# A change to a kernel

A Trainium2 kernel in raw Bass. Each change is traced through the code before it is run; then its result is given, and at the end why.

## The inputs

From the reference program:

~~~python
kernel_name = 'mk_xattn_ffn_d2_seqx_r4_66c015'
~~~

The reference program's inputs, by name, type and shape:

~~~text
x: float32 [2, 1024, 256]
ctx_768: float32 [2, 77, 192]
mask_BxS_bf1: bool [2, 1024]
mask_BxS2_bf1: bool [2, 77]
L0_xattn_Wq: float32 [256, 256]
L0_xattn_bq: float32 [256]
L0_xattn_Wkv: float32 [512, 192]
L0_xattn_bkv: float32 [512]
L0_xattn_Wo: float32 [256, 256]
L0_xattn_bo: float32 [256]
L0_ffn_Wg: float32 [8, 256]
L0_ffn_W1: float32 [8, 1024, 256]
L0_ffn_b1: float32 [8, 1024]
L0_ffn_Wo: float32 [256, 512]
L0_ffn_bo: float32 [256]
L1_xattn_Wq: float32 [256, 128]
L1_xattn_Wk: float32 [192, 128]
L1_xattn_Wv: float32 [192, 256]
L1_xattn_W_film_in: float32 [256, 512]
L1_xattn_b_film_in: float32 [512]
L1_xattn_W_film_out: float32 [256, 512]
L1_xattn_b_film_out: float32 [512]
L1_xattn_g_norm_in: float32 [256]
L1_xattn_b_norm_in: float32 [256]
L1_xattn_g_norm_out: float32 [256]
L1_xattn_b_norm_out: float32 [256]
L1_xattn_g_ffn: float32 [256]
L1_xattn_b_ffn: float32 [256]
L1_xattn_W1: float32 [256, 1024]
L1_xattn_b1: float32 [1024]
L1_xattn_W2: float32 [1024, 256]
L1_xattn_b2: float32 [256]
L1_xattn_log_dt: float32 [256]
L1_xattn_A_re: float32 [256, 64]
L1_xattn_A_im: float32 [256, 64]
L1_xattn_C_re: float32 [256, 64]
L1_xattn_C_im: float32 [256, 64]
L1_xattn_D_skip: float32 [256]
L1_xattn_mod_gate: float32 []
L1_ffn_w_gate: float32 [256, 8]
L1_ffn_w_expert: float32 [256, 256]
L1_ffn_b_expert: float32 [256]
~~~

## The kernel

This version passes the check below. Parts that the changes do not touch are left out, as marked.

~~~python
import math
from contextlib import ExitStack
import concourse.bass as bass
from concourse import mybir
P = 128
NB, L, D = 2, 1024, 256
NT, TB = NB * L // P, L // P
KD = D // P
BLK = 512
NBLK = NB * L // BLK
S2, DC = 77, 192
CC = DC // 2
H0, DH0 = 16, 16
HG = 8
GW = HG * S2
BW = GW // 2
NCH = 5
NE, HID0 = 8, 512
H1, DH1, TOPK = 4, 32, 32
SW = H1 * S2
NS = 64
R = 32
HID1 = 1024
CAP = 100.0
BIAS_ROW = 96
NSEL = 2
ST = (NSEL * NB * L + NE * (P - 1)) // P
FLOOR = -0.5 + 1.0 / 512
KCH, KPARTS = 4, 8
KOFF = 2
KW = 32
FREQ = (0, 2, 1, 3)
# ... lines 33 to 39 stand in the diff
BROWS = 2 * 32 + NE
HUGE = 1.0e30
TAKEN = -3.0e38
ROUND = 1.5 * 2.0 ** 23
EPS = 1e-5
F32 = mybir.dt.float32
# ... lines 46 to 50 left out
AX = mybir.AxisListType.X
# ... lines 52 to 55 left out
    def done(self, ins):
        self.n += 1
        ins.then_inc(self.sem, 1)
    def settle(self):
        self.eng.wait_ge(self.sem, self.n)
def build(nc, d, out, last="F"):
    ctx = ExitStack()
    with ctx:
        def sb(name, shape, dt=F32):
            return ctx.enter_context(nc.sbuf_tensor(name, shape, dt))
        def sem(name):
            return ctx.enter_context(nc.semaphore(name))
        stages = "ABCDEF"[:"ABCDEF".index(last) + 1]
        ps = ctx.enter_context(nc.psum_tensor("ps", [P, 8, BLK], F32))
        X = sb("X", [P, NT, D])
        ident = sb("ident", [P, P])
        ones = sb("ones", [P, P])
        tri = sb("tri", [P, P])
# ... lines 74 to 80 stand in the diff
        wq0, wo0 = sb("wq0", [P, KD, D]), sb("wo0", [P, KD, D])
        wk0, wv0 = sb("wk0", [CC, 2, D]), sb("wv0", [CC, 2, D])
        bias0 = sb("bias0", [P, 3, KD])
        ctxT = sb("ctxT", [CC, 2, NB * S2])
        wg0, wof = sb("wg0", [P, KD, NE]), sb("wof", [P, 4, D])
        wq1, wk1, wv1 = sb("wq1", [P, D]), sb("wk1", [CC, 2, P]), sb("wv1", [CC, 2, D])
        b1 = sb("b1", [P, HID1 // P])
        gb_ffn = sb("gb_ffn", [P, 2, KD])
        wx = sb("wx", [P, KD, D + NE])
        rows = sb("rows", [P, 9, D])
        BO0, BOF, GNI, BNI, GNO, BNO, B2, DSKIP, BEXP = range(9)
        mgate = sb("mgate", [P, 1])
        b1p = sb("b1p", [P, HID1 // P])
        tmask8, vmask8 = sb("tmask8", [P, NT], U8), sb("vmask8", [P, NB, S2], U8)
        bstat = sb("bstat", [P, TB + 2, 6])
        mv = sb("mv", [P, 3 * TB, 2])
        rstd = sb("rstd", [P, 3 * TB])
        arena = sb("arena", [P, ARENA])
        class Region:
            def __init__(self, at=0):
                self.at = at
            def take(self, *dims):
# ... lines 103 to 105 left out
                assert self.at <= ARENA, self.at
# ... lines 107 to 129 left out
        KT = rb.take(R, NS)
# ... lines 131 to 141 left out
        assert ra.at <= ARENA - KD * NE * 2 * HID0
        xg, xTg = rb.take(2, D), rb.take(2, KD, P)
        sig, gt, bof = rb.take(2, HID0), rb.take(2, HID0), rb.take(2, D)
# ... lines 145 to 149 left out
        ends8, te = rb.take(ST, NE), rb.take(ST)
        idw = [rb.take(ST) for _ in range(4)]
# ... lines 152 to 156 left out
        hieq, hival = (rtab.take(NSEL * NT * ST // 2).bitcast(F16).rearrange("p (c h) -> p c h", h=ST) for _ in range(2))
        assert rtab.at <= 2 * NB * GW
        lowhot = KT.rearrange("p a b -> p (a b)").bitcast(F16).rearrange("p (i j c) -> p i j c", j=4, c=P)
        assert rb.at <= at_C and at_C + 2 * KD * BLK <= ARENA - KD * NE * 2 * HID0
        cw = sb("cw", [P, NSEL + 1, NT])
        idsU, destU = sb("idsU", [P, ST], U32), sb("destU", [P, ST], U32)
        slotid = sb("slotid", [P, ST])
        teI = sb("teI", [P, ST], I32)
# ... lines 165 to 171 stand in the diff
        KS0n, KSCn = rk.take(D), rk.take(D)
        DF = rk.take(4, L)
        keep_k = rk.at
        kp = sb("kp", [P, 20, P])
# ... lines 176 to 180 left out
        rc = Region(keep_k)
        U, XIN = rc.take(NT, D), rc.take(NT, D)
# ... lines 183 to 188 stand in the diff
        kb1 = rc.take(NB, SW)
        vT1 = rc.take(KD, NB * S2)
        k1T = rc.take(NB * S2)
        maskrow = rc.take(SW).bitcast(BF16).rearrange("p (b n) -> p b n", b=NB)
        tmask = rc.take(NT)
        Sc, Rk, Ex = rc.take(2, SW), rc.take(2, SW), rc.take(2, SW)
        top, topx = rc.take(2, H1, TOPK), rc.take(2, H1, TOPK)
        smC = rc.take(2, 4, H1)
        a77 = rc.take(2, S2)
# ... lines 198 to 200 left out
        wfilm = Region(at_C).take(KD, 2, 2 * D)
        FX = Region(keep_kl).take(16, P)
        XS0 = Region(keep_kl + 2048).take(4, 2, 2, D)
        yg = [Region(at).take(NSEL, 4, HID0) for at in (0, keep_k + NT * D, keep_kl + 2048, 0)]
        G, GT = Region(keep_kl + 2048 + 4096).take(2, HID0), Region(keep_k + 12 * D).take(2, 4, P)
        SD = Region(keep_kl - (L // P) * D).take(2, 2, 2 * D)
        rd = Region(keep_c)
        YF0, FI = rd.take(4, 4, D), rd.take(16, P)
        assert rd.at <= keep_kl - (L // P) * D
# ... lines 210 to 214 left out
        hT = Region(keep_c).take(HID1 // P, BLK)
# ... lines 216 to 226 left out
        scr_k = nc.dram_tensor("scr_k", [L, D], F32, kind="Internal").ap()
# ... lines 228 to 243 left out
        def load(eng, dst, src, signal):
            eng.dma_start(dst, src).then_inc(s[signal], 16)
# ... lines 246 to 251 left out
        def stage_end(name, eng):
            ends[name] += 1
            eng.drain().then_inc(s["stage_end"], 1)
            eng.wait_ge(s["stage_end"], len(ENGINES) * ends[name])
        def ln_stats(v, own, src, n, at, signal, bs=0):
# ... lines 257 to 272 left out
        def chan(i, c):
            v = kp[:, i, :].rearrange("p (j c) -> p j c", j=2)[:, :, c * 16:(c + 1) * 16]
            return v.unsqueeze(3).broadcast_to([P, 2, 16, R])
        def bank(i, n=BLK):
            return ps[:, i, 0:n]
        @block.sync
        def _(sp):
            load(sp, wk0[:], chunked("wk0", 2), "wA_in")
            load(sp, wv0[:], chunked("wv0", 2), "wA_in")
            load(sp, bias0[:], d["bias0"].rearrange("p (a k) -> p a k", a=3), "wA_in")
            load(sp, ctxT[:], chunked("ctxT", 2), "wA_in")
            load(sp, X[:, 0:TB, :], d["x"].rearrange("b (t p) n -> p (b t) n", p=P)[:, 0:TB, :], "x_in0")
            load(sp, wq0[:], chunked("wq0", KD), "wA_in")
            load(sp, wo0[:], chunked("wo0", KD), "wA_in")
# ... lines 287 to 293 stand in the diff
            for i in range(3):
                load(sp, b1s[0][32 * i:32 * i + NE, :], d["b1e"], "b1_in")
            for i, name in enumerate(("L0_xattn_bo", "L0_ffn_bo", "L1_xattn_g_norm_in", "L1_xattn_b_norm_in",
                                      "L1_xattn_g_norm_out", "L1_xattn_b_norm_out", "L1_xattn_b2",
                                      "L1_xattn_D_skip", "L1_ffn_b_expert")):
                load(sp, rows[:, i, :], prow(name), "rows_in")
            load(sp, wg0[:], chunked("wg0", KD), "wB_in")
            load(sp, wof[:], chunked("wof", 4), "wB_in")
            load(sp, erow[:], d["c_erow"], "wB_in")
            load(sp, slotid[:], d["c_slot"], "wB_in")
            for e in range(NE):
                load(sp, w1all[:, :, e, :], d["w1t"][e].rearrange("(k p) n -> p k n", p=P), "w1all_in")
            load(sp, wq1[:], d["wq1"], "wC_in")
            load(sp, wk1[:], chunked("L1_xattn_Wk", 2), "wC_in")
            load(sp, wv1[:], chunked("L1_xattn_Wv", 2), "wC_in")
            load(sp, mgate[:], d["mod_gate"].broadcast_to([P, 1]), "wC_in")
            load(sp, tmask8[:], d["text_mask"], "wC_in")
            load(sp, vmask8[:].rearrange("p b k -> p (b k)"),
                 d["vision_mask"].rearrange("b k -> (b k)").rearrange("(o n) -> o n", o=1).broadcast_to([P, NB * S2]),
                 "wC_in")
            load(sp, b1[:], d["b1"], "wE_in")
            load(sp, gb_ffn[:], d["gb_ffn"].rearrange("p (a k) -> p a k", a=2), "wE_in")
            load(sp, wx[:], chunked("wx", KD), "wE_in")
            sp.wait_ge(s["b1r_ready"], 3)
            for i, name in enumerate(("k_are", "k_aim", "k_cre", "k_cim")):
                load(sp, kp[:, i, :], d[name], "kparam_in")
            for h in range(2):
                load(sp, kp[h * NS:(h + 1) * NS, 4, :],
                     d["L1_xattn_log_dt"][h * P:(h + 1) * P].rearrange("(o d) -> o d", o=1).broadcast_to([NS, P]),
# ... lines 323 to 330 left out
            stage_end("sync", sp)
            if "B" in stages:
                keep_z(NBLK - 1)
                if "C" in stages:
# ... lines 335 to 342 stand in the diff
                    for k in range(NSEL):
# ... lines 344 to 357 stand in the diff
                sp.wait_ge(s["sum_ready"], 4)
                load_gated(3)
                sp.wait_ge(s["k_out"], 64)
                load(sp, KL, scr_k.rearrange("(k p) n -> p k n", p=P), "k_in")
                load(sp, DF, d["c_dftf"].rearrange("(k p) n -> p k n", p=P), "dft_in")
                load(sp, FX, d["c_dftx"].rearrange("p (a b) -> p a b", b=P), "dfx_in")
                sp.wait_ge(s["ks_ps"], 8)
                load(sp, w1, chunked("L1_xattn_W1", KD), "w2_in")
                load(sp, w2, chunked("L1_xattn_W2", HID1 // P), "w2_in")
                stage_end("sync", sp)
            if "D" in stages:
                load(sp, FI, d["c_dfti"].rearrange("p (a b) -> p a b", b=P), "dfx_in")
            if "F" in stages:
                for t in range(NT):
                    sp.wait_ge(s["xF_ready"], t + 1)
                    sp.dma_start(out.rearrange("b (t p) n -> p (b t) n", p=P)[:, t, :], X[:, t, :]).then_inc(s["stored"], 16)
                sp.wait_ge(s["stored"], 16 * NT)
            else:
                if "E" in stages:
                    sp.wait_ge(s["xE_done"], NT)
                sp.dma_start(out.rearrange("b (t p) n -> p (b t) n", p=P), X[:]).then_inc(s["stored"], 16)
                sp.wait_ge(s["stored"], 16)
        @block.tensor
        def _(pe):
            def mm(o, l, r, first, final):
                return pe.matmul(o, l, r, start=first, stop=final)
            def spectrum(m, ri, at):
                side = SD[:, (ri + m // 2) % 2, :, :].rearrange("p j (k n) -> p j k n", k=2)
                for k in range(2):
                    ins = mm(bank(at), FX[:, (ri * 4 + m) * 2 + k, :], side[:, :, k, :], k == 0, k == 1)
# ... lines 388 to 464 left out
            pe.wait_ge(s["consts_in"], 16 * 9)
# ... lines 466 to 558 left out
            if "B" in stages:
# ... lines 560 to 570 left out
                mm(bank(5, NE), ones[:], cnt8, True, True).then_inc(s["cntB_ps"], 1)
# ... lines 572 to 597 left out
                for st in range(max(ST, KOFF + KCH * KPARTS + 2)):
                    if st < ST:
# ... lines 600 to 602 left out
                        if u >= 2:
                            pe.wait_ge(s["g_ready"], u - 1)
                        for half in range(2):
                            cols = slice(half * HID0, (half + 1) * HID0)
                            o = bank(2 * (u % 2) + half)
                            mm(o, picked[:, u:u + 1].broadcast_to([BROWS, P]), b1r[:, cols], True, False)
                            for k in range(KD):
                                ins = mm(o, xTg[:, u % 2, k, :],
                                         w1all[:, k, bass.ds(e, 1), cols].rearrange("p o n -> p (o n)"), False, k == KD - 1)
                        ins.then_inc(s["h_ps"], 1)
                        if u + 2 < ST:
                            turn_x(u + 2)
                    c, h = (st - KOFF) // KPARTS - 1, (st - KOFF) % KPARTS
                    if 0 <= c < KCH and h < 2:
                        pe.wait_ge(s["k_used"], 2 * (c + 1))
                        if 2 * c + h:
                            pe.wait_ge(s["k_sb"], 2 * c + h)
                        half_rows = slice(64 * h, 64 * h + 64)
                        for c16 in range(16):
                            for jj in range(2):
                                j, w = 2 * h + jj, jj * 16 + c16
                                o = ps[32 * j:32 * j + 32, 7, c16 * R:(c16 + 1) * R]
# ... lines 625 to 648 stand in the diff
                            .then_inc(s["prepC_ps"], 1)
                pe.wait_ge(s["prepC_sb"], 7)
                for T in range(NT + 1):
# ... lines 652 to 658 left out
                    if T:
                        n = T - 1
                        pe.wait_ge(s["sumT_sb"], n + 1)
                        if n >= 2:
                            pe.wait_ge(s["xB_done"], n - 1)
# ... lines 664 to 670 stand in the diff
                        pe.wait_ge(s["uT_sb"], n - 1)
                    for k in range(KD):
                        ins = pe.transpose(ps[:, n % 2, k * P:(k + 1) * P], U[:, n, k * P:(k + 1) * P], ident[:])
                    ins.then_inc(s["uT_ps"], 1)
                def scores(n):
# ... lines 676 to 682 stand in the diff
                turn_u(0)
                turn_u(1)
                scores(0)
                for step in range(NT + 1):
# ... lines 687 to 690 left out
                    if step >= 1:
# ... lines 692 to 694 left out
                            pe.wait_ge(s["AT_sb"], n)
                        pe.transpose(ps[0:S2, 4, 0:P], a77[:, n % 2, :], ident[:]).then_inc(s["AT_ps"], 1)
# ... lines 697 to 703 stand in the diff
                        for k in range(4):
                            ins = mm(bank(5), DF[:, k, m * P:(m + 1) * P],
# ... lines 706 to 716 left out
                    if step >= 1:
# ... lines 718 to 721 left out
                        mm(bank(6 + n % 2), AT[0:BIAS_ROW + 1, n * P:(n + 1) * P], VW[0:BIAS_ROW + 1, n // TB, 0, :], True, True)\
# ... lines 723 to 725 left out
                stage_end("tensor", pe)
# ... lines 727 to 832 left out
            if "F" in stages:
# ... lines 834 to 841 left out
                mm(bank(5, NT * NE), ones[:], ohf, True, True).then_inc(s["cum_ps"], 1)
        @block.scalar
        def _(a):
            own = Steps(a, s["own_a"])
            def copy(o, i):
                return a.activation(o, i, ACT.Copy)
# ... lines 848 to 864 left out
            def put_v(i):
                a.wait_ge(s["vk_ps"], i + 1)
                if i < 4:
                    copy(vk[:, i // 2, i % 2, 0:4, :].rearrange("p c n -> p (c n)"), bank(6)).then_inc(s["vk_sb"], 1)
# ... lines 869 to 871 left out
            def put_P(u):
# ... lines 873 to 876 left out
                copy(PT[:, g, 0:4, t * P:(t + 1) * P], bank(4).rearrange("p (c n) -> p c n", c=4)).then_inc(s["pt_sb"], 1)
                if t == 3:
                    copy(PT[0:FIFTH, g, 4, :], ps[0:FIFTH, 5, :]).then_inc(s["pt_sb"], 1)
            def put_o(j, g):
# ... lines 881 to 883 left out
                copy(OT[:, g, :], bank(6)).then_inc(s["oT_sb"], 1)
# ... lines 885 to 901 left out
            def put_lg(i, at):
                a.wait_ge(s["lgT_ps"], i + 1)
                copy(lgs[:, 4 * i:4 * i + 4, :].rearrange("p t e -> p (t e)"), bank(at, 4 * NE)).then_inc(s["lgs_sb"], 1)
# ... lines 905 to 953 left out
            if "B" in stages:
# ... lines 955 to 973 left out
                def put_x(u):
# ... lines 975 to 977 left out
                    copy(xTg[:, u % 2, :, :].rearrange("p k c -> p (k c)"), ps[:, 5 + u % 2, 0:D])\
# ... lines 979 to 981 left out
                for st in range(max(ST, KOFF + KCH * KPARTS + 2)):
                    if st < ST:
                        u = st
                        a.wait_ge(s["h_ps"], u + 1)
                        if u >= 2:
                            a.wait_ge(s["g_ready"], u - 1)
                        a.activation(sig[:, u % 2, :], bank(2 * (u % 2) + 1), ACT.Sigmoid).then_inc(s["sig_ready"], 1)
                        if u + 2 < ST:
                            put_x(u + 2)
                    c, part = (st - KOFF) // KPARTS, (st - KOFF) % KPARTS
                    if 1 <= c <= KCH and part < 2:
                        a.wait_ge(s["k_ps"], 2 * (c - 1) + part + 1)
                        rowsk = slice(64 * part, 64 * part + 64)
                        copy(KT[rowsk, :, (c - 1) * 16:c * 16].rearrange("p b c -> p c b"),
                             ps[rowsk, 7, :].rearrange("p (c b) -> p c b", b=R)).then_inc(s["k_sb"], 1)
                    if 0 <= c < KCH and part in (1, 2):
# ... lines 998 to 1001 left out
                            .then_inc(s["k_sin"], 1)
                    if 0 <= c < KCH and part == 3:
# ... lines 1004 to 1016 stand in the diff
                        copy(wqk[:, g, b, :], bank(4 + 2 * b + g, SW)).then_inc(s["prepC_sb"], 1)
                for T in range(NT):
# ... lines 1019 to 1021 left out
                    copy(GT[:, T % 2, :, :].rearrange("p f c -> p (f c)"), bank(4 + T % 2)).then_inc(s["sumT_sb"], 1)
                def put_uT(n):
# ... lines 1024 to 1026 left out
                    copy(uT[:, n % 2, :, :].rearrange("p k c -> p (k c)"), ps[:, n % 2, 0:D]).then_inc(s["uT_sb"], 1)
                def put_scores(n):
                    a.wait_ge(s["sC_ps"], n + 1)
                    a.activation(Sc[:, n % 2, :], bank(2 + n % 2, SW), ACT.Copy, scale=1.0 / math.sqrt(DH1))\
                        .then_inc(s["sC_read"], 1)
                def put_spectrum(i):
                    a.wait_ge(s["xf_ps"], i + 1)
                    copy(XS0[:, i // 2, i % 2, :, :].rearrange("p j n -> p (j n)"), bank(5)).then_inc(s["xf_sb"], 1)
# ... lines 1035 to 1037 left out
                for n in range(NT + 1):
                    if n < NT:
# ... lines 1040 to 1043 left out
                        for h in range(H1):
                            a.activation(Ex[:, n % 2, h * S2:(h + 1) * S2], Sc[:, n % 2, h * S2:(h + 1) * S2], ACT.Exp,
# ... lines 1046 to 1056 left out
                            a.activation(topx[:, n % 2, h, :], top[:, n % 2, h, :], ACT.Exp, bias=smC[:, n % 2, 3, h:h + 1],
                                         accum_out=smC[:, n % 2, 0, h:h + 1]).then_inc(s["ex_sum"], 1)
                    if n:
# ... lines 1060 to 1066 stand in the diff
                            copy((KS0r, KS0i)[T // 4][:, T % 4, :], ps[:, 5, 0:D]).then_inc(s["ks_sb"], 1)
                        elif T > TB:
                            put_spectrum(T - TB - 1)
# ... lines 1070 to 1072 left out
                        copy(filmS[:, T % 2, :], bank(6 + T % 2)).then_inc(s["film_sb"], 1)
                put_spectrum(7)
                stage_end("scalar", a)
            if "D" in stages:
                a.wait_ge(s["sd_ready"], 4)
                for i, (m, ri) in enumerate(S_ORDER):
                    a.wait_ge(s["xf_ps"], 8 + i + 1)
                    copy(XS1[:, m, ri, :, :].rearrange("p j n -> p (j n)"), bank(i % 4)).then_inc(s["xf_sb"], 1)
                def put_H(b):
                    for q in range(2):
# ... lines 1083 to 1085 left out
                        copy(Hs[:, q, :], bank(HG_BANK[b][2 * q])).then_inc(s["hs_sb"], 1)
                put_H(0)
            if "E" in stages:
                def put_xT(i):
                    for t in range(4):
# ... lines 1091 to 1093 left out
                        copy(xT[:, :, t * P:(t + 1) * P], ps[:, t % 2, 0:D].rearrange("p (k c) -> p k c", k=KD))\
                            .then_inc(s["xTE_sb"], 1)
                def put_zTF(i, tiles=range(4)):
                    for t in tiles:
# ... lines 1098 to 1100 left out
                        copy(zTF[:, :, t * P:(t + 1) * P], ps[:, 6, 0:D].rearrange("p (k c) -> p k c", k=KD))\
# ... lines 1102 to 1124 left out
        def _(p):
            own = Steps(p, s["own_p"])
            p.memset(b1s[0], 0.0).then_inc(s["b1_zero"], 1)
            own.done(p.memset(neghalf[:], -0.5))
# ... lines 1129 to 1135 stand in the diff
                r, m = rstd[:, at:at + 4], nmr[:, at:at + 4]
                p.wait_ge(s[stats], count)
                own.done(p.tensor_scalar(r, mv[:, at:at + 4, 1], EPS, None, ALU.add))
# ... lines 1139 to 1153 left out
            def bias_A(T):
                p.wait_ge(s["zA_ready"], T + 1)
                p.tensor_tensor(X[:, T, :], X[:, T, :], rows[:, BO0, :], ALU.add).then_inc(s["xbA"], 1)
            rstd_A(0)
            rstd_A(1)
            p.wait_ge(s["consts_in"], 16 * 9)
            p.wait_ge(s["kv_sb"], 4)
            for i, b in ((1, 0), (1, 1), (0, 1)):
                for g in range(2):
                    p.tensor_tensor((kblk, vblk)[i][:, g, b, :].rearrange("p (h k) -> p h k", h=HG),
                                    kvT[:, i, g, b * S2:(b + 1) * S2].unsqueeze(1).broadcast_to([P, HG, S2]),
                                    mask16[:].unsqueeze(2).broadcast_to([P, HG, S2]), ALU.mult).then_inc(s["vblk_ready"], 1)
            for S in range(NU + 1):
                if S:
# ... lines 1168 to 1170 left out
                    p.tensor_tensor(pv, pv, smA[:, u % PBUF, :].unsqueeze(2).broadcast_to([P, HG, S2]), ALU.mult)\
                        .then_inc(s["probs_norm"], 1)
                if S < NU:
# ... lines 1174 to 1176 left out
                    p.tensor_tensor(hsum[:, :, 0:H2], pv[:, :, 0:H2], pv[:, :, H2 + 1:S2], ALU.add).then_inc(s["half_ready"], 1)
# ... lines 1178 to 1193 left out
            if "B" in stages:
                rstd_B(2)
            stage_end("gpsimd", p)
            if "B" in stages:
                rstd_B(3)
                for r in range(NSEL):
                    half = slice(r * NT, r * NT + NT)
                    p.wait_ge(s["hieq_ready"], r + 1)
                    p.tensor_tensor(hival[:, half, :], hieq[:, half, :],
                                    idcol[:, half].unsqueeze(2).broadcast_to([P, NT, ST]), ALU.mult)\
# ... lines 1204 to 1206 left out
                for st in range(ST + SCAT):
                    if st < ST:
# ... lines 1209 to 1213 left out
                    if st >= SCAT:
                        u = st - SCAT
                        p.wait_ge(s["g_ready"], u + 1)
                        if u == 0:
# ... lines 1218 to 1231 stand in the diff
                        if c:
                            p.wait_ge(s["k_ps"], 2 * c)
                        for i, dst in enumerate((Pr, Qr)):
# ... lines 1235 to 1247 stand in the diff
                    r0, r1_ = rstd[:, 0:TB], rstd[:, TB * (b + 1):TB * (b + 2)]
                    own.done(p.tensor_tensor(r1_, r0, r0, ALU.mult))
# ... lines 1250 to 1258 left out
                p.tensor_tensor(KL[0:1, 0, :], KL[0:1, 0, :], rows[0:1, DSKIP, :], ALU.add).then_inc(s["maskC"], 1)
                for step in range(1, NT + 2):
                    if step == 3:
                        rstd_u(1)
                    if step <= NT:
# ... lines 1264 to 1272 left out
                        p.tensor_tensor(hE, hE, smC[:, n % 2, 2, :].unsqueeze(2).broadcast_to([P, H1, S2]), ALU.mult)\
# ... lines 1274 to 1287 left out
                    if step <= NT:
# ... lines 1289 to 1294 left out
                        p.tensor_tensor(X[:, n, :], X[:, n, :], rows[:, BNO, :], ALU.add).then_inc(s["xbE"], 1)
# ... lines 1296 to 1320 left out
        def _(v):
            own = Steps(v, s["own_v"])
            def tt(o, x, y, op):
                own.done(v.tensor_tensor(o, x, y, op))
            def ts(o, x, c1, c2, op0, op1=ALU.bypass):
                own.done(v.tensor_scalar(o, x, c1, c2, op0, op1) if c2 is not None else v.tensor_scalar(o, x, c1, None, op0))
# ... lines 1327 to 1354 left out
            def norm_A(j, tiles):
# ... lines 1356 to 1358 left out
                for t in tiles:
                    normalise(v, zA[:, t, :], X[:, 4 * j + t, :], 4 * (j % 2) + t).then_inc(s["zA_ready"], 1)
# ... lines 1361 to 1363 left out
            def norm_B(j, tiles):
# ... lines 1365 to 1367 left out
                for t in tiles:
                    n = 4 * j + t
                    normalise(v, zB[:, n, :], X[:, n, :], TB + n).then_inc(s["zB_ready"], 1)
            def add_A(j, pair):
                n = 4 * j + 2 * pair
                v.wait_ge(s["oA_ps"], 2 * j + pair + 1)
                v.wait_ge(s["xbA"], n + 2)
# ... lines 1375 to 1387 left out
            def spread(i, g, b):
                v.tensor_tensor((kblk, vblk)[i][:, g, b, :].rearrange("p (h k) -> p h k", h=HG),
                                kvT[:, i, g, b * S2:(b + 1) * S2].unsqueeze(1).broadcast_to([P, HG, S2]),
                                bc(mask16[:], S2), ALU.mult).then_inc(s["kblk_ready"], 1)
# ... lines 1392 to 1395 left out
            v.wait_ge(s["consts_in"], 16 * 9)
# ... lines 1397 to 1406 left out
            for u in range(NU):
# ... lines 1408 to 1414 left out
                v.tensor_tensor(Pb[:, u % PBUF, :].rearrange("p (c h k) -> p c h k", c=2, h=4), sv,
                                mxA[:, u % PBUF, :].rearrange("p (c h) -> p c h", c=2).unsqueeze(3)
                                .broadcast_to([P, 2, 4, S2]), ALU.subtract).then_inc(s["scores_read"], 1)
# ... lines 1418 to 1438 left out
            if "B" in stages:
# ... lines 1440 to 1562 left out
                for r in range(NSEL):
                    half = slice(r * NT, r * NT + NT)
                    v.tensor_tensor(hieq[:, half, :], iota[:, 0:ST].unsqueeze(1).broadcast_to([P, NT, ST]),
                                    bc(hicol[:, half], ST), ALU.is_equal).then_inc(s["hieq_ready"], 1)
# ... lines 1567 to 1597 left out
                ts(r1[7], r1[7], 1e-9, None, ALU.add)
# ... lines 1599 to 1607 left out
                def turns4(o, r):
                    ts(r, o, ROUND, -ROUND, ALU.add, ALU.add)
# ... lines 1610 to 1613 left out
                def quads(x):
                    return x.rearrange("p (j c k) -> p j c k", j=2, k=R)
                def flat(x):
                    return x.rearrange("p c k -> p (c k)")
                for st in range(max(ST, KOFF + KCH * KPARTS)):
                    if st < ST:
                        u = st
                        v.wait_ge(s["sig_ready"], u + 1)
# ... lines 1622 to 1627 stand in the diff
                    if st in (1, 4, 5):
                        more_coefficients((1, 4, 5).index(st))
                    if c < 0:
                        continue
                    if part < 2:
                        ang = tk[2 * part]
                        tts(quads(ang), chan(TURN, c), ramps[:, part, :].unsqueeze(1).unsqueeze(1).broadcast_to([P, 2, 16, R]), ALU.mult)
# ... lines 1635 to 1648 left out
                        tt(quads(flat(Pr)), quads(flat(Pr)), chan(16, c), ALU.mult)
                        tt(quads(flat(Pi)), quads(flat(Pi)), chan(16, c), ALU.mult)
                        own.settle()
# ... lines 1652 to 1661 stand in the diff
                ts(tmask, tmask8[:], 1.0 / H1, None, ALU.mult)
                v.wait_ge(s["prepC_sb"], 1)
                for b in range(NB):
                    v.tensor_tensor(kb1[:, b, :].rearrange("p (h k) -> p h k", h=H1),
                                    k1T[:, b * S2:(b + 1) * S2].unsqueeze(1).broadcast_to([P, H1, S2]),
                                    bc(mask32[:], S2), ALU.mult).then_inc(s["prepC_v"], 1)
                def sum_gated(T):
# ... lines 1669 to 1672 left out
                    ts(G[:, T % 2, :], yg[i][:, 0, t, :], cw[:, 0, T:T + 1], None, ALU.mult)
# ... lines 1674 to 1676 left out
                def stats_u(n):
                    v.wait_ge(s["xB_done"], n + 1)
                    own.done(v.bn_stats(bstat[:, n % TB, :], X[:, n, :]))
# ... lines 1680 to 1684 left out
                def norm_u(b, tiles):
                    v.wait_ge(s["k_out"], 64)
                    v.wait_ge(s["lnC_rstd"], b + 1)
# ... lines 1688 to 1703 stand in the diff
                                sc, sh = VW[r97, b, 0, 0:D], VW[r97, b, 0, D:2 * D]
                                tt(xn[r97, 0, :], sc, rows[r97, BNI, :], ALU.mult)
# ... lines 1706 to 1709 left out
                            v.nop().then_inc(s["prepC_v"], 1)
                film_rows()
                for T in range(NT + 2):
                    if T < NT:
                        sum_gated(T)
                    if T >= 2:
                        n = T - 2
                        v.wait_ge(s["oB_ps"], n + 1)
                        v.tensor_tensor(X[:, n, :], X[:, n, :], ps[:, 6 + n % 2, 0:D], ALU.add).then_inc(s["xB_done"], 1)
# ... lines 1719 to 1778 left out
            if "D" in stages:
# ... lines 1780 to 1820 left out
                def second_block_end(b, r):
                    x, Z = spectra(b), (YF0, YF1)[b][:, :, 2 + r, :]
                    ka, kb, kfirst = ((KS0r, KS0i, None), (KS0i, KS0r, KS0n))[r]
                    one = product(tmpD[:, 0], x(0, 1), ka, None)
# ... lines 1825 to 1868 left out
            if "E" in stages:
# ... lines 1870 to 1889 left out
                def norm_F(i):
# ... lines 1891 to 1893 left out
                    for t in range(4):
                        normalise(v, zF[:, i % 2, t, :], X[:, 4 * i + t, :], 4 + t).then_inc(s["zF_ready"], 1)
# ... lines 1896 to 1949 left out
            if "F" in stages:
# ... lines 1951 to 1981 left out
                for T in range(NT):
                    stt(X[:, T, :], yF[:, T, :], r16[:, 5, T:T + 1], X[:, T, :], ALU.mult, ALU.add).then_inc(s["xF_ready"], 1)
def mirrored(x):
    import numpy as np
    v = x.reshape((NB, TB // 2, 2, P) + x.shape[2:])
    return np.ascontiguousarray(np.stack([v[:, :, 0], v[:, :, 1, ::-1]], 2).reshape(x.shape))
def host_inputs(inp):
    import numpy as np
    A = {k: np.ascontiguousarray(np.asarray(x)) for k, x in inp.items()}
    o = {}
    o["x"] = mirrored(A["x"])
    p = np.arange(P)
    o["c_ident"] = np.eye(P, dtype=np.float32)
    o["c_tri"] = (p[:, None] <= p[None, :]).astype(np.float32)
# ... lines 1996 to 2002 stand in the diff
    t = np.arange(N // 2)[:, None].astype(np.int64)
    ang = 2 * np.pi * ((t * f) % N) / N
    fwd = np.concatenate([np.cos(ang), -np.sin(ang)], 1)
    fwd[:, N // 2] = 1.0 - 2.0 * (np.arange(N // 2) % 2)
    o["c_dftf"] = fwd.astype(np.float32)
    def half_step(t, m, ri):
        freq = 4 * p[None, :].astype(np.int64) + FREQ[m]
        a = np.pi * (((2 * t[:, None].astype(np.int64) + 1) * freq) % (2 * N)) / N
        w = (np.cos(a), -np.sin(a))[ri]
# ... lines 2012 to 2015 left out
    o["c_dftx"] = np.concatenate([half_step(ts_[k], m, ri) for ri in range(2) for m in range(4) for k in range(2)], 1)\
        .astype(np.float32)
    weight = np.full((4, 2, P), 2.0 / N)
    weight[0, :, 0] /= 2
    o["c_dfti"] = np.concatenate([half_step(ts_[q], m, ri).T * weight[m, ri][:, None]
                                  for q in range(2) for m in range(4) for ri in range(2)], 1).astype(np.float32)
# ... lines 2022 to 2024 left out
    def columns(*v):
        return np.concatenate([x.reshape(-1, P) for x in v]).T
    o["bias0"] = columns(A["L0_xattn_bq"], bkv[:, 0].reshape(D), bkv[:, 1].reshape(D))
    o["ctxT"] = A["ctx_768"].reshape(NB * S2, DC).T
# ... lines 2029 to 2062 left out
~~~

## The check

Each version is built for the chip and then run in the instruction-level simulator with its race detector on. The run must end, and the outputs must be finite and agree with the reference within bounds. A version can fail by a data race, a semaphore race, a deadlock, NaN or inf, wrong values, a read of memory that it has not written, or a refusal by the build. The simulator fills memory that was never written with NaN and refuses most reads of bytes that still belong to an earlier tile.

## Change 1, to the kernel above

~~~diff
--- before.py
+++ after.py
@@ -33,7 +33,7 @@
 XSLOT = (0, 1, 3, 2)
 HG_BANK = ((2, 3, 4, 5), (2, 3, 0, 1))
 S_ORDER = ((0, 0), (1, 0), (2, 1), (3, 1), (0, 1), (1, 1), (2, 0), (3, 0))
-ARENA = 37144
+ARENA = 37376
 LAG = 3
 PBUF, LATE = LAG + 1, LAG - 2
 SCAT = 4
@@ -74,7 +74,7 @@
         trib, onesb = sb("trib", [P, P], BF16), sb("onesb", [P, P], BF16)
         neghalf, negone = sb("neghalf", [P, 8]), sb("negone", [P, H1])
         mask16, mask32 = sb("mask16", [P, HG]), sb("mask32", [P, H1])
-        desc8 = sb("desc8", [P, 4, NE])
+        desc8 = sb("desc8", [P, 1, NE])
         ramps = sb("ramps", [P, 2, R])
         trir = sb("trir", [P, P])
         halfpi = sb("halfpi", [P, 1])
@@ -165,7 +165,7 @@
         b1r = sb("b1r", [BROWS, 2 * HID0], BF16)
         picked = sb("picked", [BROWS, ST], BF16)
         erow = sb("erow", [BROWS, 1])
-        onerow = sb("onerow", [1, P], BF16)
+        onerow = onesb[0:1, :]
         iota, pcol = sb("iota", [P, P]), sb("pcol", [P, 1])
         rk = Region()
         KS0r, KS0i, KSCr, KSCi = (rk.take(4, D) for _ in range(4))
@@ -183,6 +183,7 @@
         assert rc.at == at_C
         AT, VW = rc.take(NT * P), rc.take(NB, 2, 2 * D)
         keep_c = rc.at
+        assert keep_c <= ARENA - KD * NE * 2 * HID0
         uT = rc.take(2, KD, P)
         wqk = rc.take(KD, NB, SW)
         filmS = Region(rc.at).take(2, 2 * D)
@@ -287,7 +288,7 @@
             for dst, name in ((ident, "c_ident"), (tri, "c_tri"), (mask16, "c_mask16"), (mask32, "c_mask32"),
                               (trir, "c_trir"), (iota, "c_iota"), (pcol, "c_pcol")):
                 load(sp, dst[:], d[name], "consts_in")
-            load(sp, desc8[:], d["c_desc8"].rearrange("p (a b) -> p a b", a=4), "consts_in")
+            load(sp, desc8[:], d["c_desc8"].rearrange("p (a b) -> p a b", a=1), "consts_in")
             load(sp, ramps[:], d["c_ramps"].rearrange("p (a b) -> p a b", a=2), "consts_in")
             load(sp, X[:, TB:NT, :], d["x"].rearrange("b (t p) n -> p (b t) n", p=P)[:, TB:NT, :], "x_in1")
             sp.wait_ge(s["b1_zero"], 1)
@@ -335,8 +336,15 @@
                     sp.wait_ge(s["lgT_ps"], NBLK)
                     load(sp, wfilm[:, :, 0, :], chunked("L1_xattn_W_film_in", KD), "wfilm_in")
                     load(sp, wfilm[:, :, 1, :], chunked("L1_xattn_W_film_out", KD), "wfilm_in")
-                stage_end("sync", sp)
+                    sp.wait_ge(s["maskC"], 1)
+                    for b in range(NB):
+                        load(sp, VW[BIAS_ROW:BIAS_ROW + 1, b, :, :].rearrange("p a b -> p (a b)"), d["b_film"], "bfilm_in")
             if "C" in stages:
+                sp.wait_ge(s["k_sb"], 2 * KCH)
+                for j in range(4):
+                    sp.dma_start(scr_k.rearrange("(a b) n -> a b n", b=R)[:, :, j * NS:(j + 1) * NS],
+                                 KT[32 * j:32 * j + 32, :, :]).then_inc(s["k_out"], 16)
+                sp.wait_ge(s["xbA"], 2 * NT)
                 for i in range(2):
                     sp.wait_ge(s[f"gs{i}"], 16 * ((ST + 1 - i) // 2))
                 def load_gated(i):
@@ -344,14 +352,7 @@
                         rowsb = scr_g[(k * NT + 4 * i) * P:(k * NT + 4 * i + 4) * P, :]
                         load(sp, yg[i][:, k, :, :], rowsb.rearrange("(t p) n -> p t n", p=P), f"gy{i % 2}")
                 load_gated(0)
-                sp.wait_ge(s["prepC_v"], 1)
-                for b in range(NB):
-                    load(sp, VW[BIAS_ROW:BIAS_ROW + 1, b, :, :].rearrange("p a b -> p (a b)"), d["b_film"], "bfilm_in")
                 load_gated(1)
-                sp.wait_ge(s["k_sb"], 2 * KCH)
-                for j in range(4):
-                    sp.dma_start(scr_k.rearrange("(a b) n -> a b n", b=R)[:, :, j * NS:(j + 1) * NS],
-                                 KT[32 * j:32 * j + 32, :, :]).then_inc(s["k_out"], 16)
                 sp.wait_ge(s["gy0"], 32)
                 load_gated(2)
                 sp.wait_ge(s["gy1"], 32)
@@ -625,24 +626,25 @@
                                 mm(o, Pr[half_rows, w, :], Qr[half_rows, w, :], True, False)
                                 ins = mm(o, Pi[half_rows, w, :], Qi[half_rows, w, :], False, True)
                         ins.then_inc(s["k_ps"], 1)
-                stage_end("tensor", pe)
             if "C" in stages:
                 pe.wait_ge(s["wC_in"], 16 * 6)
                 for c in range(2):
-                    ins = mm(bank(0, NB * S2), wk1[:, c, :], ctxT[:, c, :], c == 0, c == 1)
+                    ins = mm(bank(4, NB * S2), wk1[:, c, :], ctxT[:, c, :], c == 0, c == 1)
                 ins.then_inc(s["prepC_ps"], 1)
                 for g in range(2):
                     for c in range(2):
-                        ins = mm(bank(1 + g, NB * S2), wv1[:, c, g * P:(g + 1) * P], ctxT[:, c, :], c == 0, c == 1)
+                        ins = mm(bank(5 + g, NB * S2), wv1[:, c, g * P:(g + 1) * P], ctxT[:, c, :], c == 0, c == 1)
                     ins.then_inc(s["prepC_ps"], 1)
                 pe.wait_ge(s["prepC_sb"], 3)
                 pe.wait_ge(s["wfilm_in"], 32)
+                pe.wait_ge(s["g_ready"], ST)
+                pe.wait_ge(s["k_sb"], 2 * KCH)
                 for b in range(NB):
                     for io in range(2):
                         for g in range(2):
-                            ins = mm(ps[0:S2, 2 * b + io, :], vT1[:, g, b * S2:(b + 1) * S2], wfilm[:, g, io, :], g == 0, g == 1)
+                            ins = mm(ps[0:S2, (2, 3, 0, 1)[2 * b + io], :], vT1[:, g, b * S2:(b + 1) * S2], wfilm[:, g, io, :], g == 0, g == 1)
                         ins.then_inc(s["prepC_ps"], 1)
-                pe.wait_ge(s["prepC_v"], 3)
+                pe.wait_ge(s["prepC_v"], 2)
                 for b in range(NB):
                     for g in range(2):
                         mm(bank(4 + 2 * b + g, SW), wq1[:, g * P:(g + 1) * P], kb1[:, b, :], True, True)\
@@ -664,7 +666,7 @@
                         for f in range(4):
                             ins = mm(ps[:, 6 + n % 2, 0:D], GT[:, n % 2, f, :], wof[:, f, :], f == 0, f == 3)
                         ins.then_inc(s["oB_ps"], 1)
-                pe.wait_ge(s["prepC_v"], 7)
+                pe.wait_ge(s["prepC_v"], 6)
                 def turn_u(n):
                     pe.wait_ge(s["u_ready"], n + 1)
                     if n >= 2:
@@ -676,7 +678,7 @@
                     pe.wait_ge(s["uT_sb"], n + 1)
                     if n >= 2:
                         pe.wait_ge(s["sC_read"], n - 1)
-                    mm(bank(2 + n % 2, SW), onerow[:], maskrow[0:1, n // TB, :], True, False)
+                    mm(bank(2 + n % 2, SW), onerow, maskrow[0:1, n // TB, :], True, False)
                     for k in range(KD):
                         ins = mm(bank(2 + n % 2, SW), uT[:, n % 2, k, :], wqk[:, k, n // TB, :], False, k == KD - 1)
                     ins.then_inc(s["sC_ps"], 1)
@@ -697,7 +699,7 @@
                     if 1 <= step <= 8:
                         m = step - 1
                         if m == 0:
-                            pe.wait_ge(s["maskC"], 3)
+                            pe.wait_ge(s["maskC"], 4)
                             pe.wait_ge(s["dft_in"], 16)
                         else:
                             pe.wait_ge(s["ks_done"], m)
@@ -1004,13 +1006,12 @@
                         a.wait_ge(s["kv_arg"], 2 * c + 2)
                         for mag in (Pr, Qr):
                             a.activation(mag, mag, ACT.Exp).then_inc(s["mag_ready"], 1)
-                stage_end("scalar", a)
             if "C" in stages:
                 a.wait_ge(s["prepC_ps"], 1)
-                copy(k1T[:, :], bank(0, NB * S2)).then_inc(s["prepC_sb"], 1)
+                copy(k1T[:, :], bank(4, NB * S2)).then_inc(s["prepC_sb"], 1)
                 for g in range(2):
                     a.wait_ge(s["prepC_ps"], 2 + g)
-                    copy(vT1[:, g, :], bank(1 + g, NB * S2)).then_inc(s["prepC_sb"], 1)
+                    copy(vT1[:, g, :], bank(5 + g, NB * S2)).then_inc(s["prepC_sb"], 1)
                 for b in range(NB):
                     for g in range(2):
                         a.wait_ge(s["prepC_ps"], 8 + 2 * b + g)
@@ -1060,7 +1061,7 @@
                         T = n - 1
                         a.wait_ge(s["AT_ps"], T + 1)
                         if T == 0:
-                            a.wait_ge(s["maskC"], 2)
+                            a.wait_ge(s["maskC"], 3)
                         copy(AT[0:S2, T * P:(T + 1) * P], ps[0:S2, 4, 0:P]).then_inc(s["AT_sb"], 1)
                         if T < TB:
                             a.wait_ge(s["ks_ps"], T + 1)
@@ -1129,7 +1130,6 @@
             own.done(p.memset(negone[:], -1.0))
             own.done(p.memset(ones[:], 1.0))
             own.done(p.memset(onesb[:], 1.0))
-            own.done(p.memset(onerow[:], 1.0))
             own.done(p.memset(halfpi[:], math.pi / 2))
             own.settle()
             def ln_shift(at, stats, count, signal):
@@ -1218,14 +1218,17 @@
                             p.wait_ge(s["te_ready"], 1)
                         p.indirect_dma_start(scr_g, bass.IndirectOffsetOnAxis(ap=destU[:, u:u + 1], axis=0),
                                              gt[:, u % 2, :], None).then_inc(s[f"gs{u % 2}"], 16)
+                    if st == 27 and "C" in stages:
+                        p.memset(VW[:], 0.0).then_inc(s["maskC"], 1)
                     if st >= SCAT and st % 2 == 0 and st < SCAT + 2 * NT:
                         T = (st - SCAT) // 2
-                        own.settle()
                         if T == 0:
                             p.wait_ge(s["cw_ready"], 1)
+                        else:
+                            p.wait_ge(s["xbA"], NT + T)
                         own.done(p.tensor_scalar(bof[:, T % 2, :], rows[:, BOF, :], cw[:, NSEL, T:T + 1], None, ALU.mult))
                         own.settle()
-                        own.done(p.tensor_tensor(X[:, T, :], X[:, T, :], bof[:, T % 2, :], ALU.add))
+                        p.tensor_tensor(X[:, T, :], X[:, T, :], bof[:, T % 2, :], ALU.add).then_inc(s["xbA"], 1)
                     c, part = (st - KOFF) // KPARTS, (st - KOFF) % KPARTS
                     if 0 <= c < KCH and part == 5:
                         p.wait_ge(s["kp_par"], 1)
@@ -1235,13 +1238,12 @@
                             p.tensor_tensor(dst.rearrange("p (j c) r -> p j c r", j=2), chan(6, c),
                                             ramps[:, i, :].unsqueeze(1).unsqueeze(1).broadcast_to([P, 2, 16, R]), ALU.mult)\
                                 .then_inc(s["kv_arg"], 1)
-                stage_end("gpsimd", p)
             if "C" in stages:
                 p.wait_ge(s["prepC_ps"], 7)
                 p.memset(AT[:, :], 0.0).then_inc(s["maskC"], 1)
-                p.wait_ge(s["maskC"], 1)
+                p.wait_ge(s["maskC"], 2)
                 p.memset(AT[BIAS_ROW:BIAS_ROW + 1, :], 1.0).then_inc(s["maskC"], 1)
-                p.wait_ge(s["maskC"], 2)
+                p.wait_ge(s["maskC"], 3)
                 def rstd_u(b):
                     ln_rstd(p, own, TB, 0, "lnC_stats", b + 1, "lnC_rstd")
                     p.wait_ge(s["lnC_rstd"], b + 1)
@@ -1622,6 +1624,14 @@
                         if u >= 2:
                             v.wait_ge(s[f"gs{u % 2}"], 16 * (u // 2))
                         v.tensor_tensor(gt[:, u % 2, :], bank(2 * (u % 2)), sig[:, u % 2, :], ALU.mult).then_inc(s["g_ready"], 1)
+                    if st == ST - 3 and "C" in stages:
+                        v.wait_ge(s["wC_in"], 16 * 6)
+                        v.wait_ge(s["bfilm_in"], 16 * NB)
+                        row = VW[BIAS_ROW:BIAS_ROW + 1, :, :, :]
+                        one = row[:, :, :, 0:D]
+                        ts(row, row, mgate[BIAS_ROW:BIAS_ROW + 1, 0:1], None, ALU.mult)
+                        own.settle()
+                        ts(one, one, 1.0, None, ALU.add)
                     c, part = (st - KOFF) // KPARTS, (st - KOFF) % KPARTS
                     if c >= KCH:
                         continue
@@ -1652,10 +1662,8 @@
                     elif part == 7:
                         tts(flat(Pr), flat(Pr), tk[0], ALU.subtract)
                         v.tensor_tensor(flat(Pi), flat(Pi), tk[1], ALU.add).then_inc(s["k_used"], 1)
-                stage_end("vector", v)
             if "C" in stages:
-                v.wait_ge(s["wC_in"], 16 * 6)
-                v.memset(VW[:], 0.0).then_inc(s["prepC_v"], 1)
+                v.wait_ge(s["prepC_ps"], 1)
                 for b in range(NB):
                     ts(maskrow[0:1, b, :].rearrange("p (h k) -> p h k", h=H1),
                        vmask8[0:1, b, :].unsqueeze(1).broadcast_to([1, H1, S2]), HUGE, -HUGE, ALU.mult, ALU.add)
@@ -1688,16 +1696,10 @@
                     for t in tiles:
                         normalise(v, U[:, b * TB + t, :], X[:, b * TB + t, :], t).then_inc(s["u_ready"], 1)
                 def film_rows():
-                    v.wait_ge(s["bfilm_in"], 16 * NB)
-                    row = VW[BIAS_ROW:BIAS_ROW + 1, :, :, :]
-                    one = row[:, :, :, 0:D]
-                    ts(row, row, mgate[BIAS_ROW:BIAS_ROW + 1, 0:1], None, ALU.mult)
-                    own.settle()
-                    ts(one, one, 1.0, None, ALU.add)
                     for b in range(NB):
                         for io in range(2):
                             v.wait_ge(s["prepC_ps"], 3 + 2 * b + io + 1)
-                            ts(VW[0:S2, b, io, :], ps[0:S2, 2 * b + io, :], mgate[0:S2, 0:1], None, ALU.mult)
+                            ts(VW[0:S2, b, io, :], ps[0:S2, (2, 3, 0, 1)[2 * b + io], :], mgate[0:S2, 0:1], None, ALU.mult)
                             own.settle()
                             if io == 0:
                                 r97 = slice(0, BIAS_ROW + 1)
@@ -1996,7 +1998,7 @@
     o["c_mask16"] = (p[:, None] // DH0 == np.arange(HG)[None, :]).astype(np.float32)
     o["c_mask32"] = (p[:, None] // DH1 == np.arange(H1)[None, :]).astype(np.float32)
     o["c_trir"] = np.ascontiguousarray(o["c_tri"].T)
-    o["c_desc8"] = np.tile(np.arange(NE, 0, -1, dtype=np.float32), (P, 4))
+    o["c_desc8"] = np.tile(np.arange(NE, 0, -1, dtype=np.float32), (P, 1))
     o["c_ramps"] = np.tile(np.concatenate([R * np.arange(R), np.arange(R)]).astype(np.float32), (P, 1))
     N = L
     f = np.concatenate([4 * p + r for r in FREQ])[None, :].astype(np.int64)
~~~

### Trace

1. The diff, in order.
- ARENA 37144→37376. `desc8` [P,4,NE]→[P,1,NE], with its load and host array. `onerow` becomes `onesb[0:1, :]`.
- A new assert on `keep_c`.
- Sync: waits `maskC` 1 and loads row 96 of VW in B; the KT store moves before the gated loads; a new wait `xbA` 2*NT.
- All five engines lose the B `stage_end`.
- PE: prep matmuls move to banks 4, 5, 6; film matmuls to (2,3,0,1), behind `g_ready` and `k_sb`. `prepC_v` waits drop by one, `maskC` waits rise by one.
- Scalar: banks follow; `maskC` 2→3.
- Gpsimd: VW memset at st 27; the bias adds signal `xbA`.
- Vector: the gate of row 96 moves to st == ST-3, and the C entry waits `prepC_ps` 1.

2. Layout. KS* take 4*4*256 = 4096, KS0n and KSCn 512, DF 4096, so keep_k = 8704. U and XIN add 8192, giving at_C = 16896. AT is 16896..18944 and VW 18944..20992, so keep_c = 20992. The limit is 37376 - 16384 = 20992, so the assert holds with equality. With the old ARENA the limit was 20760 and VW would have overlapped w1all. B's other buffers obey `rb.at <= at_C`, with 2*KD*BLK = 2048 more ending at 18944. VW is free during B as far as the printed asserts tell.

3. Space, in bytes per partition, before the change. X and constants through `halfpi`: 19428. Weights through `mgate` and `b1p`: 48544. Masks and statistics: 49242. Arena 148576: 197818. cw, ids, slotid, teI (ST = 5112//128 = 39): 198634. b1r, picked, erow, onerow: 201020. iota and pcol: 201536. kp 10240: 211776. The change adds 928 and frees 96 + 256, net 576, giving 212352. The Trainium skill's SBUF page leaves about 208 KiB = 212992 usable. That leaves about 450 for padding and for any tensors in lines left out. Tight, but nothing printed exceeds it.

4. `desc8` consumers are left out. Host shape (P,8) fits "p (a b)" with a=1. A consumer that needs four copies would be refused, but no printed line shows one.

5. `onerow`: bf16 ones on partition 0, stationary against `maskrow[0:1, ...]`, also bf16 on partition 0. `own.done(p.memset(onesb[:], 1.0))` writes it and the A barrier, which remains, orders it before scores. Closed.

6. Stage counts. Each of the five engines drops exactly one `stage_end`, and the target is 5*ends[name], so later barriers stay matched.

7. VW chain. Gpsimd at st 27 memsets VW, maskC = 1. Sync waits 1 and issues two DMAs to row 96, bfilm_in = 32. Vector at st 36 waits 32 and `wC_in` 96 (six loads, mgate among them), scales, settles, adds 1. Does this cycle? Gpsimd at st 27 needs `g_ready` 24, which vector gives at st 23; sync needs `zB_ready`, `lgT_ps` and maskC before the loads. No cycle. At st 36 c = 34//8 = 4, so `continue` follows. film_rows settles after its first write, before rows 0..96 are read.

8. maskC now counts VW 1, AT memset 2, AT row 3, KL 4, all from gpsimd. The waits are sync 1, gpsimd 2 and 3, scalar 3, PE 4. Each matches.

9. xbA. A's bias gives 16; the adds at st 4, 6, ..., 34 give 16 more. T=1 waits 17 and T=15 waits 31, each meaning that the preceding add is complete; so bof slot T%2 has been released by add T-2. T=0 has no predecessor on bof. Write-to-read of bof still has `own.settle()`. `add_A` waits at most 14+2 = 16 and is before the barrier. Sync's 32 is reached without needing anything sync does later.

10. PSUM without the barrier. Last x transposes: u=37 in bank 6, u=38 in bank 5. PE must have the copied xTg of u=38 before its last h matmul (the wait itself is in lines left out), so banks 5 and 6 are empty. Bank 4 has no printed use in the expert loop. Banks 0..3 are read by vector and scalar up to u=38; `g_ready` ST covers vector directly and scalar through `sig_ready`. Bank 7 is read by the K copies; `k_sb` 8 precedes the bank 4..7 wqk matmuls, and `prepC_sb` 3 covers banks 4..6. Film index 2*b+io maps identically in writer and reader.

11. prepC counts. prepC_ps: 1, 2, 3, film 4..7, wqk 8..11. prepC_v: kb1 1, 2, film nops 3..6. PE waits 2 and 6. Vector's kb1 needs only prepC_sb 1, so PE's wait is reachable.

12. w1all overlay (20992 up). Do C writes land while PE still reads weights? Scalar writes k1T after prepC_ps 1, and vector writes maskrow, tmask, kb1 after `v.wait_ge(s["prepC_ps"], 1)`. The Trainium skill's TensorE page states that matmuls complete in program order, so all expert matmuls have ended. Gpsimd's AT memset waits prepC_ps 7, after film has read wfilm in the same bytes.

13. Gated loads. yg[0] is 0..4096 and yg[1] 12800..16896, over B buffers. gs0 waits 16*20 and gs1 16*19, all 39 scatters, so gt, sig, xTg are done. `xbA` 32 frees bof. `k_sb` 8 means PE has read Pr, Pi, Qr, Qi, after vector's k_used. Could yg[0] overwrite KT while its store runs? The old order loaded yg[0] and yg[1] before that store was even issued, with KT full, so a correct earlier version requires KT to lie elsewhere. The same placement applies to GT at 11776..12800. U and DF still wait `k_out` 64. yg[2], above keep_kl, follows all scatters and so all w1all reads.

14. X between gpsimd's bias add and vector's `X + ps`: sync waits xbA 32 before any gy load, the gated sum needs gy0, and oB_ps follows from it. Ordered.

15. Weighing. No printed line shows a fault. The riskiest new access is the VW memset at st 27, closed by the assert at 20992 and, for its readers, by maskC 1 then bfilm_in 32. Remaining doubt is the byte margin and the unseen `desc8` consumer. The forecast is a pass.

Verdict before the run: it passes the check (chance of passing: 80 in 100).

### Result

The version passed the check. It also gave the right result on a Trainium2 chip.

## Why change 1 passed

A near version failed with a data race:

~~~text
RaceCondition: Single-core race (core 0)
WRITE(arena) without proper synchronization with prior op WRITE(arena) which is Pool instruction #154, but this WRITE is only synchronized with Pool instructions through #153.
Prior Instruction I-5829 :  PL Memset out=[dt.float32@arena_set+18944:[[37376, 128], [1, 2048]]] mode=Const constant=0  update:S[maskC]++1
Current Instruction I-7068 : DVE TensorCopy wait:S[lgT_ps]>=4 out=[dt.float32@arena_set+20680:[[37376, 128], [1, 32]]] in=[dt.float32@ps_set:[[4096, 128], [1, 32]]]  update:S[own_v]++1
~~~

From that version to this one:

~~~diff
--- before.py
+++ after.py
@@ -1197,6 +1197,4 @@
             if "B" in stages:
                 rstd_B(3)
-                if "C" in stages:
-                    p.memset(VW[:], 0.0).then_inc(s["maskC"], 1)
                 for r in range(NSEL):
                     half = slice(r * NT, r * NT + NT)
@@ -1221,4 +1219,6 @@
                         p.indirect_dma_start(scr_g, bass.IndirectOffsetOnAxis(ap=destU[:, u:u + 1], axis=0),
                                              gt[:, u % 2, :], None).then_inc(s[f"gs{u % 2}"], 16)
+                    if st == 27 and "C" in stages:
+                        p.memset(VW[:], 0.0).then_inc(s["maskC"], 1)
                     if st >= SCAT and st % 2 == 0 and st < SCAT + 2 * NT:
                         T = (st - SCAT) // 2
@@ -1625,5 +1625,5 @@
                             v.wait_ge(s[f"gs{u % 2}"], 16 * (u // 2))
                         v.tensor_tensor(gt[:, u % 2, :], bank(2 * (u % 2)), sig[:, u % 2, :], ALU.mult).then_inc(s["g_ready"], 1)
-                    if st == KOFF + KCH * KPARTS and "C" in stages:
+                    if st == ST - 3 and "C" in stages:
                         v.wait_ge(s["wC_in"], 16 * 6)
                         v.wait_ge(s["bfilm_in"], 16 * NB)
~~~

The riskiest move is zeroing VW during B. VW spans arena columns 18944 to 20992, and the message shows the vector engine writing 32 columns at 20680 after `lgT_ps` reaches 4, so B's routing data lies under VW.

In the near version, `p.memset(VW[:], 0.0)` stood right after `rstd_B(3)`, ahead of every `hieq_ready` wait. The message names Pool memset I-5829 and DVE copy I-7068, with the copy synchronised only through Pool #153 while the memset is #154. Either write could land last.

Here the memset sits under `if st == 27 and "C" in stages:`. Pool has by then passed `p.wait_ge(s["hieq_ready"], r + 1)` for both r, and `p.wait_ge(s["g_ready"], u + 1)` for u = 23, which is 24. The vector engine signals these after the routing copy in its in-order stream. The rule, two writes to the same bytes by different engines need an ordering wait, comes from the message; the waits come from the code. The last readers of those columns are in left-out lines; the clean run supports them.

Afterwards `maskC` 1 releases the row loads and `bfilm_in` 32 releases the gating. Moving that gate to `st == ST - 3` is likely timing only.

The trace in hindsight. The forecast was right, but the main risk was closed by a wrong reason. Step 2, "VW is free during B as far as the printed asserts tell": false. The message shows a B write at 20680 to 20712, and `assert ra.at <= ARENA - KD * NE * 2 * HID0` lets `ra` reach 20992, through VW. Step 15, "closed by the assert at 20992": false; that assert only keeps VW below w1all. The `hieq_ready` and `g_ready` waits before st 27 order the memset after the routing write.
Step 7 has the needed count, `g_ready` 24, but used it only against a cycle. Steps 4, 10 and 13 rest partly on left-out lines. Step 3's 212352 recounts correctly; the result settles the byte margin and the `desc8` consumer.

To carry over. When a write to an overlaid buffer is moved into an earlier stage, list that stage's live data in the same columns and find the wait that follows its last use. An assert on where one region ends does not show that the other regions leave it free.
